# A change to a kernel

A Trainium2 kernel in raw Bass. Each change is traced through the code before it is run; then its result is given, and at the end why.

## The inputs

From the reference program:

~~~python
kernel_name = 'mk_dlrm_tower_d1_rec_r8_702ea5'
~~~

The reference program's inputs, by name, type and shape:

~~~text
r_dense_x: float32 [2048, 128]
ids: int32 [2048, 26]
tbl_0: float32 [1250, 128]
tbl_1: float32 [12500, 128]
tbl_2: float32 [1250, 128]
tbl_3: float32 [125000, 128]
tbl_4: float32 [1250, 128]
tbl_5: float32 [1250, 128]
tbl_6: float32 [1000, 128]
tbl_7: float32 [1000, 128]
tbl_8: float32 [12500, 128]
tbl_9: float32 [1000, 128]
tbl_10: float32 [1000, 128]
tbl_11: float32 [1000, 128]
tbl_12: float32 [1000, 128]
tbl_13: float32 [1250, 128]
tbl_14: float32 [12500, 128]
tbl_15: float32 [1000, 128]
tbl_16: float32 [1000, 128]
tbl_17: float32 [12500, 128]
tbl_18: float32 [12500, 128]
tbl_19: float32 [1000, 128]
tbl_20: float32 [12500, 128]
tbl_21: float32 [1250, 128]
tbl_22: float32 [1000, 128]
tbl_23: float32 [1250, 128]
tbl_24: float32 [1250, 128]
tbl_25: float32 [12500, 128]
W_top1: float32 [479, 512]
b_top1: float32 [512]
W_top2: float32 [512, 256]
b_top2: float32 [256]
W_top3: float32 [256, 1]
~~~

## The kernel

This version passes the check below. Lines that stand in the diff are not repeated here, as marked.

~~~python
from contextlib import ExitStack
import concourse.bass as bass
from concourse import mybir
F32 = mybir.dt.float32
F32R = mybir.dt.float32r
I32 = mybir.dt.int32
ALU = mybir.AluOpType
ACT = mybir.ActivationFunctionType
B, D, F = 2048, 128, 26
NF = F + 1
H1, H2 = 512, 256
P = 128
SLOT = 32
TILE = P
PAIR = 2 * TILE
STEPS = B // PAIR
S4 = P // SLOT
GROUPS = TILE // S4
JB = 7
JS = S4 * JB
GW = 256
SETG = 4
SETS = GROUPS // SETG
N1, N2 = H1 // P, H2 // P
OH_FIELDS = (6, 7, 9, 10, 11, 12, 15)
OH_ROWS = 1000
KT = 8
# ... lines 28 to 36 stand in the diff
OS = NG + 1
# ... lines 38 to 44 stand in the diff
        sb = lambda name, shape, dt=F32: ctx.enter_context(nc.sbuf_tensor(name, shape, dt))
# ... lines 46 to 52 stand in the diff
        w3_sb = sb("w3_sb", [P, N2])
        b1_sb = sb("b1_sb", [P, N1])
# ... lines 55 to 91 stand in the diff
        quad_transposed = sem("quad_transposed")
        quad_h = sem("quad_h")
        quad_l = sem("quad_l")
        x_kept = sem("x_kept")
# ... lines 96 to 102 stand in the diff
        h1_h = sem("h1_h")
        h1_l = sem("h1_l")
        w2_done = sem("w2_done")
        h2_made = sem("h2_made")
        w3_done = sem("w3_done")
        y_made = sem("y_made")
        y_turned = sem("y_turned")
        y_out = sem("y_out")
        block = ctx.enter_context(nc.Block())
        f32 = lambda ap: ap.bitcast(F32)
# ... lines 113 to 123 stand in the diff
            for a in range(2):
                ks = slice(KH * a, KH * (a + 1))
                chunks.append((rows_of[:, ks, :], OH_P, tab[0:OH_P, n, 0, ks, :], tab[0:OH_P, n, 1, ks, :]))
        TAB_CHUNKS = len(chunks)
        for jj in range(JB + 1):
            src = w1_pairs[:, jj, :] if jj < JB else w1_dense
            chunks.append((src, P, w1_sb[:, 0, jj, :], w1_sb[:, 1, jj, :]))
# ... lines 131 to 153 stand in the diff
                    for k in range(QUADS):
                        if not first:
                            pool.wait_ge(quad_transposed, 2 * QUADS * t - 2 * QUADS + QUADS * u + k + 1)
                            pool.sem_inc(room_seen, 1)
                        for v in quad_slots[k]:
                            if v < NG:
                                f = GATHERED[v]
                                pool.indirect_dma_start(
                                    out=rows[u][:, v, :], out_offset=None, in_=gathered[v],
                                    in_offset=bass.IndirectOffsetOnAxis(ap=idx[u][:, f:f + 1], axis=0),
                                ).then_inc(rows_in[u][k], 16)
            gather(0, True)
            with pool.Fori(1, STEPS) as t:
                gather(t, False)
        @block.sync
        def _(sp):
            def load(t, u, first):
                if not first:
                    sp.wait_ge(rows_in[u][QUADS - 1], ROWS_IN[-1] * t)
                sp.dma_start(idx[u][:], ids_t[2 * t + u]).then_inc(idx_in[u], 16)
                if not first:
                    sp.wait_ge(quad_transposed, 2 * QUADS * t - QUADS * (1 - u))
# ... lines 176 to 191 stand in the diff
                    load_ids(t + 1, False)
                spread(t, 0, first)
                if not last:
# ... lines 195 to 206 stand in the diff
            step(STEPS - 1, False, True)
            sp.wait_ge(y_made, STEPS + 1)
            sp.dma_start(out.rearrange("(t p) o -> t (p o)", p=TILE), y_rows[:]).then_inc(y_out, 16)
# ... lines 210 to 390 stand in the diff
                    pe.wait_ge(quad_l, 2 * QUADS * t + m - 1)
                pe.wait_ge(rows_in[u][k], ROWS_IN[k] * t + ROWS_IN[k])
                if XS in quad_slots[k]:
                    pe.wait_ge(x_in[u], 16 * t + 16)
# ... lines 395 to 436 stand in the diff
                    for n in range(N2):
# ... lines 438 to 471 stand in the diff
def kernel(**inputs):
    import numpy as np
    import concourse.bacc as bacc
    from concourse.bass_utils import run_bass_kernel_spmd
    arrays = {name: np.ascontiguousarray(a) for name, a in inputs.items()}
    arrays["ids_oh"] = np.ascontiguousarray(arrays["ids"][:, list(OH_FIELDS)].T)
    w1 = arrays.pop("W_top1")
    pairs = NF * (NF - 1) // 2
    row = np.zeros((NF, NF), np.int64)
    a, b = np.triu_indices(NF, k=1)
    row[a, b] = row[b, a] = np.arange(pairs)
    i, j = np.nonzero(~np.eye(NF, dtype=bool))
    vec = np.array(SLOT_OF)
    laid = np.zeros((S4, SLOT, JB, H1), w1.dtype)
    laid[j // JB, i, j % JB] = w1[row[vec[i], vec[j]]]
    arrays["w1_pairs"] = laid.reshape(P, JB, H1)
    arrays["w1_dense"] = np.ascontiguousarray(w1[pairs:])
    arrays["w2"] = np.ascontiguousarray(arrays.pop("W_top2").reshape(N1, P, H2).transpose(1, 0, 2))
    arrays["w3"] = np.ascontiguousarray(arrays.pop("W_top3").reshape(N2, P).T)
    arrays["b1"] = np.ascontiguousarray(arrays.pop("b_top1").reshape(N1, P).T)
    arrays["b2"] = np.ascontiguousarray(arrays.pop("b_top2").reshape(N2, P).T)
    nc = bacc.Bacc("TRN2", target_bir_lowering=False, num_devices=1)
    ap = {name: nc.dram_tensor(name, a.shape, mybir.dt.from_np(a.dtype), kind="ExternalInput").ap()
          for name, a in arrays.items()}
    out = nc.dram_tensor("y", (B, 1), F32, kind="ExternalOutput").ap()
    tower_kernel(nc, ap["r_dense_x"], ap["ids"], ap["ids_oh"], [ap[f"tbl_{f}"] for f in GATHERED],
                 [ap[f"tbl_{f}"] for f in OH_FIELDS], ap["w1_pairs"], ap["w1_dense"],
                 ap["w2"], ap["w3"], ap["b1"], ap["b2"], out)
    return run_bass_kernel_spmd(nc, [arrays], core_ids=[0]).results[0]["y"]
~~~

## The check

Each version is built for the chip and then run in the instruction-level simulator with its race detector on. The run must end, and the outputs must be finite and agree with the reference within bounds. A version can fail by a data race, a semaphore race, a deadlock, NaN or inf, wrong values, a read of memory that it has not written, or a refusal by the build. The simulator fills memory that was never written with NaN and refuses most reads of bytes that still belong to an earlier tile. The race detector takes semaphore waits and drains, with what follows from them, as order. Queue order serves between TensorE's matmuls and transposes, except in the row-tile case below; on another engine it does not order a compute instruction's write after an earlier compute instruction's read, whatever the distance. It also counts as data races, when nothing orders them, two engines on one PSUM bank and 32-partition quadrant, reads included; two matmuls from different row tiles of one tiling mode into one bank and quadrant; and two Pool instructions in which different Q7 cores both read or both write the same 16 partitions, the cores being counted from each operand's start partition. A wait on an engine's compute instruction covers its earlier compute instructions. Most reads of SBUF or PSUM bytes last written under another tensor's name are refused, padding included.

## Change 1, to the kernel above

~~~diff
--- before.py
+++ after.py
@@ -28,9 +28,13 @@
 OH_P = OH_ROWS // KT
 KH = KT // 2
 NOH = len(OH_FIELDS)
-HALVES = 2 * NOH
 ITEMS = [list(range(i, min(NOH, i + 2))) for i in range(0, NOH, 2)]
 NI = len(ITEMS)
+FILLS = [(i, k, 4 // len(tb)) for i, tb in enumerate(ITEMS) for k in range(0, KT, 4 // len(tb))]
+NFILL = len(FILLS)
+EARLY = 2
+EARLY_T = ITEMS[EARLY - 1][-1] + 1
+FIRST_LATE = next(h for h, f in enumerate(FILLS) if f[0] == EARLY)
 GATHERED = tuple(f for f in range(F) if f not in OH_FIELDS)
 NG = len(GATHERED)
 XS = NG
@@ -38,7 +42,12 @@
 SLOT_OF = GATHERED + (F,) + OH_FIELDS
 QF = 4
 QUADS = (NG + 1) // QF
-assert QUADS * QF == NG + 1 and NI % 2 == 0
+assert QUADS * QF == NG + 1 and NI - EARLY == 2 and NFILL % 2 == 0 and FIRST_LATE == SETS
+LATE = [("fill", FIRST_LATE), ("fill", FIRST_LATE + 1)]
+for _k in range(QUADS):
+    LATE += [("quad", _k)] + ([("fill", FIRST_LATE + 2 + _k)] if FIRST_LATE + 2 + _k < NFILL else [])
+AHEAD = [("fill", h) for h in range(FIRST_LATE)]
+L1_FROM = 2
 def tower_kernel(nc, x, ids, ids_oh, gathered, oh_tables, w1_pairs, w1_dense, w2, w3, b1, b2, out):
     ctx = ExitStack()
     with ctx:
@@ -46,7 +55,8 @@
         ps = lambda name, shape: ctx.enter_context(nc.psum_tensor(name, shape, F32))
         sem = lambda name: ctx.enter_context(nc.semaphore(name))
         ident = sb("ident", [P, P])
-        row_of = sb("row_of", [P, KT], I32)
+        first_row_i = sb("first_row_i", [P, 1], I32)
+        first_row = sb("first_row", [P, 1])
         tab = sb("tab", [P, NOH, 2, KT, D], F32R)
         w1_sb = sb("w1_sb", [P, 2, JB + 1, H1], F32R)
         w2_sb = sb("w2_sb", [P, 2, N1, H2], F32R)
@@ -55,37 +65,41 @@
         b2_sb = sb("b2_sb", [P, N2])
         idx = [sb(f"idx{u}", [P, F], I32) for u in range(2)]
         rows = [sb(f"rows{u}", [P, NG + 1, D]) for u in range(2)]
-        ids_b = sb("ids_b", [P, NOH, PAIR], I32)
-        onehot = [sb(f"onehot{r}", [P, KH, PAIR], F32R) for r in range(2)]
+        ids_b = sb("ids_b", [P, NOH, PAIR])
+        onehot = [sb(f"onehot{r}", [P, 4 * PAIR], F32R) for r in range(2)]
         emb = sb("emb", [P, GROUPS, 2, S4, SLOT], F32R)
-        emb_oh = sb("emb_oh", [P, NOH, TILE])
+        held = [sb("held0", [P, EARLY_T, TILE]),
+                sb("held1", [P, NOH, TILE])]
+        x_held = sb("x_held", [P, 2, S4, GROUPS], F32R)
         xz = sb("xz", [P, 2, 2, S4, GROUPS], F32R)
         gram = [sb(f"gram{u}", [P, JS, GROUPS]) for u in range(2)]
-        zh = sb("zh", [P, 2 * S4, JB, GROUPS], F32R)
-        zl = sb("zl", [P, 2 * S4, JB, GROUPS], F32R)
+        zh = sb("zh", [P, 2, S4, JB, GROUPS], F32R)
+        zl = sb("zl", [P, 2, S4, JB, GROUPS], F32R)
         h1 = sb("h1", [P, N1, PAIR])
         h1h = sb("h1h", [P, N1, PAIR], F32R)
         h1l = sb("h1l", [P, N1, PAIR], F32R)
-        h2 = sb("h2", [P, N2, PAIR])
+        h2 = h1[:, 0:N2, :]
         y_sb = sb("y_sb", [P, 2 * STEPS])
         y_rows = sb("y_rows", [2 * STEPS, TILE])
+        turn = [nc.dram_tensor(f"turn{u}", (S4, SLOT, S4, JB * GROUPS), F32).ap() for u in range(2)]
         ps_t = [ps(f"ps_t{i}", [P, QF, TILE]) for i in range(2)]
         ps_g = [ps(f"ps_g{i}", [P, SETG, GW]) for i in range(2)]
         ps_m = [ps(f"ps_m{i}", [P, 2, PAIR]) for i in range(2)]
         consts_made = sem("consts_made")
         small_in = sem("small_in")
-        chunk_in = [sem(f"chunk_in{r}") for r in range(4)]
+        chunk_in = [sem(f"chunk_in{r}") for r in range(3)]
         chunk_h = sem("chunk_h")
         chunk_l = sem("chunk_l")
         pads_zeroed = sem("pads_zeroed")
         room_seen = sem("room_seen")
         idx_in = [sem(f"idx_in{u}") for u in range(2)]
         ids_in = sem("ids_in")
+        ids_less = sem("ids_less")
         x_in = [sem(f"x_in{u}") for u in range(2)]
         rows_in = [[sem(f"rows_in{u}_{k}") for k in range(QUADS)] for u in range(2)]
         onehot_made = sem("onehot_made")
         onehot_used = sem("onehot_used")
-        item_h = sem("item_h")
+        item_out = sem("item_out")
         item_l = sem("item_l")
         held_h = sem("held_h")
         held_l = sem("held_l")
@@ -96,7 +110,8 @@
         set_done = sem("set_done")
         set_h = sem("set_h")
         set_moved = sem("set_moved")
-        gram_spread = [sem(f"gram_spread{u}") for u in range(2)]
+        gram_out = [sem(f"gram_out{u}") for u in range(2)]
+        z_in = [sem(f"z_in{u}") for u in range(2)]
         z_h = sem("z_h")
         z_l = sem("z_l")
         w1_done = sem("w1_done")
@@ -113,11 +128,9 @@
         x_t = x.rearrange("(t p) d -> t p d", p=TILE)
         ids_t = ids.rearrange("(t p) f -> t p f", p=TILE)
         quad_slots = [range(k * QF, (k + 1) * QF) for k in range(QUADS)]
-        SPREADS = 16 * S4 * S4
         ROWS_IN = [16 * sum(v < NG for v in quad_slots[k]) for k in range(QUADS)]
-        ORDER = [w for k in range(max(NI, QUADS)) for w in
-                 ([("item", k)] if k < NI else []) + ([("quad", k)] if k < QUADS else [])]
-        item_fills = [2 * ITEMS[i][-1] + 2 for i in range(NI)]
+        fills_to = [max(h for h, f in enumerate(FILLS) if f[0] == i) + 1 for i in range(NI)]
+        ends_item = {n - 1: i for i, n in enumerate(fills_to)}
         chunks = []
         for n in range(NOH):
             rows_of = oh_tables[n].rearrange("(p k) d -> p k d", k=KT)
@@ -131,23 +144,26 @@
         for a in range(2):
             cs = slice(a * N1 // 2, (a + 1) * N1 // 2)
             chunks.append((w2[:, cs, :], P, w2_sb[:, 0, cs, :], w2_sb[:, 1, cs, :]))
-        flat = [t[:].rearrange("p a b -> p (a b)") for t in (h1, gram[0], gram[1])]
-        stages = [flat[0][:, 0:512], flat[0][:, 512:1024], flat[1][:, 0:512], flat[2][:, 0:512]]
+        STAGES = [t[:].rearrange("p a b -> p (a b)")[:, 0:512] for t in (h1, gram[0], gram[1])]
+        NS = len(STAGES)
         def staged(c):
-            src, parts, hi, _ = chunks[c]
-            at = stages[c % 4][0:parts, :]
+            _, parts, hi, _ = chunks[c]
+            at = STAGES[c % NS][0:parts, :]
             return at if len(hi.shape) == 2 else at.rearrange("p (a b) -> p a b", a=hi.shape[1])
-        def by_vector(part, slots):
-            return emb[:, :, part, :, slots.start:slots.stop].rearrange("p g s f -> p f g s")
+        def by_vector(part, a, b):
+            return emb[:, :, part, :, a:b].rearrange("p g s f -> p f g s")
         def grouped(ap):
             return ap.rearrange("p f (g s) -> p f g s", s=S4)
+        def columns(h):
+            _, _, kb = FILLS[h]
+            return onehot[h % 2][0:OH_P, :].rearrange("p (k n b) -> p k n b", k=kb, b=PAIR)
         @block.gpsimd
         def _(pool):
             nc.gpsimd.memset(ident[:], 0.0).then_inc(consts_made, 1)
             pool.wait_ge(consts_made, 1)
             nc.gpsimd.affine_select(out=ident[:], in_=ident[:], compare_op=ALU.not_equal, fill=1.0, base=0,
                                     pattern=[[-1, P]], channel_multiplier=1).then_inc(consts_made, 1)
-            nc.gpsimd.iota(row_of[:], pattern=[[1, KT]], base=0, channel_multiplier=KT).then_inc(consts_made, 1)
+            nc.gpsimd.iota(first_row_i[:], pattern=[[1, 1]], base=0, channel_multiplier=-KT).then_inc(consts_made, 1)
             def gather(t, first):
                 for u in range(2):
                     pool.wait_ge(idx_in[u], 16 * t + 16)
@@ -176,16 +192,20 @@
                 sp.dma_start(rows[u][:, XS, :], x_t[2 * t + u]).then_inc(x_in[u], 16)
             def load_ids(t, first):
                 if not first:
-                    sp.wait_ge(onehot_made, HALVES * t)
-                sp.dma_start(ids_b[:], ids_oh[:, bass.ts(t, PAIR)].partition_broadcast(P)).then_inc(ids_in, 16)
+                    sp.wait_ge(onehot_made, NFILL * t)
+                sp.dma_start(ids_b[:].bitcast(I32), ids_oh[:, bass.ts(t, PAIR)].partition_broadcast(P)
+                             ).then_inc(ids_in, 16)
             def spread(t, u, first):
+                sp.wait_ge(set_moved, 2 * SETS * t + SETS * (u + 1))
+                for s in range(S4):
+                    sp.dma_start(turn[u][:, :, s, :].rearrange("q i c -> i q c"),
+                                 gram[u][SLOT * s:SLOT * (s + 1), :, :].rearrange("i (q j) g -> i q (j g)", q=S4)
+                                 ).then_inc(gram_out[u], 16)
                 if not first and u == 0:
                     sp.wait_ge(w1_done, 2 * t)
-                sp.wait_ge(set_moved, 2 * SETS * t + SETS * (u + 1))
-                for s in range(S4):
-                    for q in range(S4):
-                        sp.dma_start(f32(zl[SLOT * q:SLOT * (q + 1), S4 * u + s, :, :]),
-                                     gram[u][SLOT * s:SLOT * (s + 1), JB * q:JB * (q + 1), :]).then_inc(gram_spread[u], 16)
+                sp.wait_ge(gram_out[u], 16 * S4 * t + 16 * S4)
+                sp.dma_start(f32(zl[:, u]).rearrange("p s j g -> p (s j g)"),
+                             turn[u].rearrange("q i s c -> (q i) (s c)")).then_inc(z_in[u], 16)
             def step(t, first, last):
                 if not last:
                     load(t + 1, 0, False)
@@ -195,12 +215,13 @@
                     load(t + 1, 1, False)
                 spread(t, 1, first)
             load(0, 0, True)
-            load(0, 1, True)
             load_ids(0, True)
             for c, (src, _, _, _) in enumerate(chunks):
-                if c >= 4:
-                    sp.wait_ge(chunk_l, c - 3)
-                sp.dma_start(staged(c), src).then_inc(chunk_in[c % 4], 16)
+                if c >= NS:
+                    sp.wait_ge(chunk_l, c - NS + 1)
+                sp.dma_start(staged(c), src).then_inc(chunk_in[c % NS], 16)
+                if c == NS:
+                    load(0, 1, True)
             step(0, True, False)
             with sp.Fori(1, STEPS - 1) as t:
                 step(t, False, False)
@@ -210,181 +231,256 @@
             sp.wait_ge(y_out, 16)
         @block.scalar
         def _(act):
-            for dst, src in ((b1_sb, b1), (b2_sb, b2), (w3_sb, w3)):
-                act.dma_start(dst[:], src).then_inc(small_in, 16)
-            for c, (_, _, hi, _) in enumerate(chunks):
-                act.wait_ge(chunk_in[c % 4], 16 * (c // 4 + 1))
-                nc.scalar.copy(hi, staged(c)).then_inc(chunk_h, 1)
-            act.wait_ge(chunk_l, len(chunks))
-            act.wait_ge(small_in, 48)
+            def chunk(c):
+                act.wait_ge(chunk_in[c % NS], 16 * (c // NS + 1))
+                nc.scalar.copy(chunks[c][2], staged(c)).then_inc(chunk_h, 1)
+            def less(t):
+                act.wait_ge(ids_in, 16 * t + 16)
+                nc.scalar.activation(ids_b[:], ids_b[:].bitcast(I32), ACT.Identity,
+                                     bias=first_row[:, 0:1]).then_inc(ids_less, 1)
             def item(t, i):
-                act.wait_ge(onehot_used, HALVES * t + item_fills[i])
+                act.wait_ge(onehot_used, NFILL * t + fills_to[i])
                 a, n = ITEMS[i][0], len(ITEMS[i])
-                nc.scalar.copy(emb_oh[:, a:a + n, :], ps_m[i % 2][:, 0:n, TILE:PAIR])
-                nc.scalar.copy(by_vector(0, slice(OS + a, OS + a + n)),
-                               grouped(ps_m[i % 2][:, 0:n, 0:TILE])).then_inc(item_h, 1)
+                nc.scalar.copy(held[1][:, a:a + n, :], ps_m[i % 2][:, 0:n, TILE:PAIR])
+                src = ps_m[i % 2][:, 0:n, 0:TILE]
+                if i < EARLY:
+                    nc.scalar.copy(held[0][:, a:a + n, :], src).then_inc(item_out, 1)
+                else:
+                    nc.scalar.copy(by_vector(0, OS + a, OS + a + n), grouped(src)).then_inc(item_out, 1)
+            def unhold(t, u):
+                act.wait_ge(item_out, NI * t + (NI if u else EARLY))
+                n = held[u].shape[1]
+                nc.scalar.copy(by_vector(0, OS, OS + n), grouped(held[u][:])).then_inc(held_h, 1)
             def quad(t, u, k):
                 m = QUADS * u + k
                 act.wait_ge(quad_transposed, 2 * QUADS * t + m + 1)
-                nc.scalar.copy(by_vector(0, slice(QF * k, QF * (k + 1))), grouped(ps_t[m % 2][:])).then_inc(quad_h, 1)
-            def move_sets(t, u, first):
-                for c in range(SETS):
-                    act.wait_ge(set_done, 2 * SETS * t + SETS * u + c + 1)
-                    if c == 0 and not first:
-                        act.wait_ge(gram_spread[u], SPREADS * t)
-                    for s in range(S4):
-                        ss = slice(SLOT * s, SLOT * (s + 1))
-                        last = nc.scalar.activation(
-                            gram[u][ss, 0:NF, SETG * c:SETG * (c + 1)].rearrange("p j g -> p g j"),
-                            ps_g[c % 2][ss, :, JS * s:JS * s + NF], ACT.Copy, scale=0.5)
-                    last.then_inc(set_h, 1)
+                nc.scalar.copy(by_vector(0, QF * k, QF * (k + 1)), grouped(ps_t[m % 2][:])).then_inc(quad_h, 1)
+            def move_set(t, u, c, first):
+                act.wait_ge(set_done, 2 * SETS * t + SETS * u + c + 1)
+                if c == 0 and not first:
+                    act.wait_ge(gram_out[u], 16 * S4 * t)
+                for s in range(S4):
+                    ss = slice(SLOT * s, SLOT * (s + 1))
+                    last = nc.scalar.activation(
+                        gram[u][ss, 0:NF, SETG * c:SETG * (c + 1)].rearrange("p j g -> p g j"),
+                        ps_g[c % 2][ss, :, JS * s:JS * s + NF], ACT.Copy, scale=0.5)
+                last.then_inc(set_h, 1)
             def split_z(t, u):
-                act.wait_ge(gram_spread[u], SPREADS * t + SPREADS)
-                us = slice(S4 * u, S4 * (u + 1))
-                nc.scalar.copy(zh[:, us], f32(zl[:, us])).then_inc(z_h, 1)
-            def layer1(t):
-                for n in range(N1):
-                    act.wait_ge(w1_done, 2 * t + n // 2 + 1)
+                act.wait_ge(z_in[u], 16 * t + 16)
+                nc.scalar.copy(zh[:, u], f32(zl[:, u])).then_inc(z_h, 1)
+            def layer1(t, bank):
+                act.wait_ge(w1_done, 2 * t + bank + 1)
+                for i in range(2):
+                    n = 2 * bank + i
                     for to in (h1, h1h):
-                        last = nc.scalar.activation(to[:, n, :], ps_m[n // 2][:, n % 2, :], ACT.Relu,
-                                                    bias=b1_sb[:, n:n + 1])
+                        last = nc.scalar.activation(to[:, n, :], ps_m[bank][:, i, :], ACT.Relu, bias=b1_sb[:, n:n + 1])
                     last.then_inc(h1_h, 1)
             def layer2(t):
                 act.wait_ge(w2_done, t + 1)
                 for n in range(N2):
                     last = nc.scalar.activation(h2[:, n, :], ps_m[0][:, n, :], ACT.Relu, bias=b2_sb[:, n:n + 1])
                 last.then_inc(h2_made, 1)
-            def step(t, first):
+            def step(t, first, last):
                 if not first:
                     act.wait_ge(set_done, 2 * SETS * t)
                     act.wait_ge(x_kept, 2 * t)
-                    act.wait_ge(held_l, t)
-                for what, k in ORDER:
-                    item(t, k) if what == "item" else quad(t, 0, k)
-                if not first:
-                    split_z(t - 1, 1)
-                    layer1(t - 1)
-                move_sets(t, 0, first)
-                if not first:
-                    layer2(t - 1)
+                    act.wait_ge(held_l, 2 * t)
+                    unhold(t, 0)
+                for what, k in (AHEAD if first else []) + LATE:
+                    if what == "quad":
+                        quad(t, 0, k)
+                    elif k in ends_item:
+                        item(t, ends_item[k])
+                        if first and k == FIRST_LATE - 1:
+                            unhold(t, 0)
+                    if first and what == "fill" and k >= 4:
+                        for c in range(TAB_CHUNKS + (k - 4), min(len(chunks), TAB_CHUNKS + k - 3)):
+                            chunk(c)
+                if first:
+                    act.wait_ge(chunk_l, len(chunks))
+                for c in range(SETS):
+                    if c == L1_FROM and not first:
+                        split_z(t - 1, 1)
+                    move_set(t, 0, c, first)
+                    if c == L1_FROM + 2 and not first:
+                        layer1(t - 1, 0)
+                if not first:
+                    layer1(t - 1, 1)
                 act.wait_ge(x_kept, 2 * t + 1)
-                nc.scalar.copy(by_vector(0, slice(OS, NF)), grouped(emb_oh[:])).then_inc(held_h, 1)
+                unhold(t, 1)
                 for k in range(QUADS):
                     quad(t, 1, k)
-                move_sets(t, 1, first)
+                if not first:
+                    layer2(t - 1)
+                if not last:
+                    less(t + 1)
+                for c in range(SETS):
+                    move_set(t, 1, c, first)
+                    if not last and c - 1 in ends_item:
+                        if ends_item[c - 1] == 0:
+                            act.wait_ge(held_l, 2 * t + 2)
+                        item(t + 1, ends_item[c - 1])
+                if not last:
+                    item(t + 1, EARLY - 1)
                 split_z(t, 0)
-            step(0, True)
-            with act.Fori(1, STEPS) as t:
-                step(t, False)
+            for dst, src in ((b1_sb, b1), (b2_sb, b2), (w3_sb, w3)):
+                act.dma_start(dst[:], src).then_inc(small_in, 16)
+            act.wait_ge(consts_made, 4)
+            less(0)
+            for c in range(TAB_CHUNKS):
+                chunk(c)
+            act.wait_ge(small_in, 48)
+            step(0, True, False)
+            with act.Fori(1, STEPS - 1) as t:
+                step(t, False, False)
+            step(STEPS - 1, False, True)
             split_z(STEPS - 1, 1)
-            layer1(STEPS - 1)
+            layer1(STEPS - 1, 0)
+            layer1(STEPS - 1, 1)
             layer2(STEPS - 1)
         @block.vector
         def _(dve):
-            nc.vector.memset(f32(emb[:, :, :, :, NF:SLOT].rearrange("p g h s f -> p (g h s) f")), 0.0)
-            for c, (_, _, hi, lo) in enumerate(chunks):
+            def chunk(c):
                 dve.wait_ge(chunk_h, c + 1)
+                _, _, hi, lo = chunks[c]
                 nc.vector.tensor_tensor(lo, staged(c), f32(hi), ALU.subtract).then_inc(chunk_l, 1)
-            for u in range(2):
-                nc.vector.memset(gram[u][:, NF:JS, :], 0.0).then_inc(pads_zeroed, 1)
-            dve.wait_ge(consts_made, 3)
             def fill(t, h, first):
-                n, a = h // 2, h % 2
+                i, k0, kb = FILLS[h]
                 if h == 0:
-                    dve.wait_ge(ids_in, 16 * t + 16)
+                    dve.wait_ge(ids_less, t + 1)
                 if h >= 2 or not first:
-                    dve.wait_ge(onehot_used, HALVES * t + h - 1)
-                for k in range(KH):
-                    last = nc.vector.tensor_scalar(onehot[h % 2][0:OH_P, k, :], ids_b[0:OH_P, n, :],
-                                                   row_of[0:OH_P, KH * a + k:KH * a + k + 1], None, ALU.is_equal)
+                    dve.wait_ge(onehot_used, NFILL * t + h - 1)
+                for k in range(kb):
+                    a, n = ITEMS[i][0], len(ITEMS[i])
+                    last = nc.vector.tensor_scalar(columns(h)[:, k], ids_b[0:OH_P, a:a + n, :], float(k0 + k), None,
+                                                   ALU.is_equal)
                 last.then_inc(onehot_made, 1)
             def item(t, i):
-                dve.wait_ge(item_h, NI * t + i + 1)
-                a, n = ITEMS[i][0], len(ITEMS[i])
-                slots = slice(OS + a, OS + a + n)
-                nc.vector.tensor_tensor(by_vector(1, slots), grouped(ps_m[i % 2][:, 0:n, 0:TILE]),
-                                        f32(by_vector(0, slots)), ALU.subtract).then_inc(item_l, 1)
+                dve.wait_ge(item_out, NI * t + i + 1)
+                a, n = OS + ITEMS[i][0], OS + ITEMS[i][-1] + 1
+                nc.vector.tensor_tensor(by_vector(1, a, n), grouped(ps_m[i % 2][:, 0:n - a, 0:TILE]),
+                                        f32(by_vector(0, a, n)), ALU.subtract).then_inc(item_l, 1)
+            def unhold(t, u):
+                dve.wait_ge(held_h, 2 * t + u + 1)
+                n = held[u].shape[1]
+                nc.vector.tensor_tensor(by_vector(1, OS, OS + n), grouped(held[u][:]), f32(by_vector(0, OS, OS + n)),
+                                        ALU.subtract).then_inc(held_l, 1)
             def quad(t, u, k):
                 m = QUADS * u + k
-                slots = slice(QF * k, QF * (k + 1))
+                a, n = QF * k, QF * (k + 1)
                 dve.wait_ge(quad_h, 2 * QUADS * t + m + 1)
-                nc.vector.tensor_tensor(by_vector(1, slots), grouped(ps_t[m % 2][:]), f32(by_vector(0, slots)),
+                nc.vector.tensor_tensor(by_vector(1, a, n), grouped(ps_t[m % 2][:]), f32(by_vector(0, a, n)),
                                         ALU.subtract).then_inc(quad_l, 1)
-            def keep_x(t, u, first):
+            def keep_x(t, u):
                 dve.wait_ge(quad_l, 2 * QUADS * t + QUADS * (u + 1))
-                if u == 0 and not first:
+                to = xz[:, :, 1] if u else x_held[:]
+                nc.vector.tensor_copy(to.rearrange("p h s g -> p g h s"), f32(emb[:, :, :, :, XS])).then_inc(x_kept, 1)
+            def unhold_x(t, first):
+                if not first:
                     dve.wait_ge(w1_done, 2 * t)
-                nc.vector.tensor_copy(xz[:, :, u].rearrange("p h s g -> p g h s"),
-                                      f32(emb[:, :, :, :, XS])).then_inc(x_kept, 1)
-            def move_sets(t, u):
-                for c in range(SETS):
-                    dve.wait_ge(set_h, 2 * SETS * t + SETS * u + c + 1)
-                    for s in range(S4):
-                        ss = slice(SLOT * s, SLOT * (s + 1))
-                        to = gram[u][ss, 0:NF, SETG * c:SETG * (c + 1)].rearrange("p j g -> p g j")
-                        last = nc.vector.tensor_tensor(to, ps_g[c % 2][ss, :, JS * (S4 + s):JS * (S4 + s) + NF], to, ALU.add)
-                    last.then_inc(set_moved, 1)
+                dve.wait_ge(x_kept, 2 * t + 1)
+                nc.vector.tensor_copy(xz[:, :, 0], f32(x_held[:]))
+            def move_set(t, u, c):
+                dve.wait_ge(set_h, 2 * SETS * t + SETS * u + c + 1)
+                for s in range(S4):
+                    ss = slice(SLOT * s, SLOT * (s + 1))
+                    to = gram[u][ss, 0:NF, SETG * c:SETG * (c + 1)].rearrange("p j g -> p g j")
+                    last = nc.vector.tensor_tensor(to, ps_g[c % 2][ss, :, JS * (S4 + s):JS * (S4 + s) + NF], to, ALU.add)
+                last.then_inc(set_moved, 1)
             def split_z(t, u):
                 dve.wait_ge(z_h, 2 * t + u + 1)
-                us = slice(S4 * u, S4 * (u + 1))
-                nc.vector.tensor_tensor(zl[:, us], f32(zl[:, us]), f32(zh[:, us]), ALU.subtract).then_inc(z_l, 1)
-            def layer1(t):
-                for n in range(N1):
+                nc.vector.tensor_tensor(zl[:, u], f32(zl[:, u]), f32(zh[:, u]), ALU.subtract).then_inc(z_l, 1)
+            def layer1(t, bank):
+                for n in range(2 * bank, 2 * bank + 2):
                     dve.wait_ge(h1_h, N1 * t + n + 1)
                     nc.vector.tensor_tensor(h1l[:, n, :], h1[:, n, :], f32(h1h[:, n, :]), ALU.subtract).then_inc(h1_l, 1)
             def keep_y(t):
                 dve.wait_ge(w3_done, t + 1)
                 nc.vector.tensor_copy(y_sb[:, bass.ts(t, 2)], ps_m[1][:, 0, 0:2]).then_inc(y_made, 1)
-            def step(t, first):
-                filled = 0
-                for what, k in ORDER:
-                    if what == "item":
-                        until = min(HALVES, item_fills[k] + 2)
-                        for h in range(filled, until):
-                            fill(t, h, first)
-                        filled = until
-                        item(t, k)
-                    else:
+            def step(t, first, last):
+                if first:
+                    fill(t, 0, True)
+                    fill(t, 1, True)
+                else:
+                    unhold(t, 0)
+                for what, k in (AHEAD if first else []) + LATE:
+                    if what == "quad":
                         quad(t, 0, k)
-                if not first:
-                    split_z(t - 1, 1)
-                    layer1(t - 1)
-                keep_x(t, 0, first)
-                move_sets(t, 0)
-                dve.wait_ge(held_h, t + 1)
-                nc.vector.tensor_tensor(by_vector(1, slice(OS, NF)), grouped(emb_oh[:]),
-                                        f32(by_vector(0, slice(OS, NF))), ALU.subtract).then_inc(held_l, 1)
+                        continue
+                    if k + 2 < NFILL:
+                        fill(t, k + 2, first)
+                    if k in ends_item and k >= FIRST_LATE:
+                        item(t, ends_item[k])
+                    if first and k == FIRST_LATE - 1:
+                        unhold(t, 0)
+                    if first and k >= 4:
+                        for c in range(TAB_CHUNKS + (k - 4), min(len(chunks), TAB_CHUNKS + k - 3)):
+                            chunk(c)
+                keep_x(t, 0)
+                if first:
+                    for u in range(2):
+                        nc.vector.memset(gram[u][:, NF:JS, :], 0.0)
+                for c in range(SETS):
+                    if c == L1_FROM and not first:
+                        split_z(t - 1, 1)
+                    move_set(t, 0, c)
+                    if c == L1_FROM + 2 and not first:
+                        layer1(t - 1, 0)
+                if not first:
+                    layer1(t - 1, 1)
+                unhold_x(t, first)
+                unhold(t, 1)
                 for k in range(QUADS):
                     quad(t, 1, k)
-                keep_x(t, 1, first)
-                if not first:
-                    keep_y(t - 1)
-                move_sets(t, 1)
+                keep_x(t, 1)
+                if not last:
+                    fill(t + 1, 0, False)
+                    fill(t + 1, 1, False)
+                for c in range(SETS):
+                    move_set(t, 1, c)
+                    if c == 0 and not first:
+                        keep_y(t - 1)
+                    if not last and c > 0:
+                        fill(t + 1, c + 1, False)
+                if not last:
+                    fill(t + 1, FIRST_LATE + 1, False)
                 split_z(t, 0)
-            step(0, True)
-            with dve.Fori(1, STEPS) as t:
-                step(t, False)
+            nc.vector.memset(f32(emb[:, :, :, :, NF:SLOT].rearrange("p g h s f -> p (g h s) f")), 0.0
+                             ).then_inc(pads_zeroed, 1)
+            dve.wait_ge(consts_made, 3)
+            nc.vector.tensor_copy(first_row[:], first_row_i[:]).then_inc(consts_made, 1)
+            for c in range(TAB_CHUNKS):
+                chunk(c)
+            step(0, True, False)
+            with dve.Fori(1, STEPS - 1) as t:
+                step(t, False, False)
+            step(STEPS - 1, False, True)
             split_z(STEPS - 1, 1)
-            layer1(STEPS - 1)
+            layer1(STEPS - 1, 0)
+            layer1(STEPS - 1, 1)
             keep_y(STEPS - 1)
             dve.wait_ge(y_turned, 1)
             nc.vector.tensor_copy(y_rows[:].rearrange("t (g s) -> t s g", s=S4),
                                   ps_t[0][0:2 * STEPS, 0, :].rearrange("t (s g) -> t s g", s=S4)).then_inc(y_made, 1)
         @block.tensor
         def _(pe):
-            def item(t, i, first):
-                if i >= 2:
-                    pe.wait_ge(item_l, NI * t + i - 1)
-                for n, tb in enumerate(ITEMS[i]):
-                    for a in range(2):
-                        h = 2 * tb + a
-                        pe.wait_ge(onehot_made, HALVES * t + h + 1)
-                        for k in range(KH):
-                            for part in range(2):
-                                last = nc.tensor.matmul(ps_m[i % 2][:, n, :], tab[0:OH_P, tb, part, KH * a + k, :],
-                                                        onehot[h % 2][0:OH_P, k, :],
-                                                        start=(a, k, part) == (0, 0, 0), stop=(a, k, part) == (1, KH - 1, 1))
-                        last.then_inc(onehot_used, 1)
+            def fill(t, h, first):
+                i, k0, kb = FILLS[h]
+                if h == 0 and not first:
+                    pe.wait_ge(h2_made, t - 1)
+                if i == 1 and h == fills_to[0] and not first:
+                    pe.wait_ge(y_made, t - 1)
+                if i >= 2 and h == fills_to[i - 1]:
+                    pe.wait_ge(item_out, NI * t + i - 1)
+                pe.wait_ge(onehot_made, NFILL * t + h + 1)
+                for k in range(kb):
+                    for n, tb in enumerate(ITEMS[i]):
+                        for part in range(2):
+                            last = nc.tensor.matmul(ps_m[i % 2][:, n, :], tab[0:OH_P, tb, part, k0 + k, :],
+                                                    columns(h)[:, k, n, :], start=(k0, k, n, part) == (0, 0, 0, 0),
+                                                    stop=(k0 + k, n, part) == (KT - 1, len(ITEMS[i]) - 1, 1),
+                                                    skip_group_check=True)
+                last.then_inc(onehot_used, 1)
             def quad(t, u, k, first):
                 m = QUADS * u + k
                 if m >= 2 or not first:
@@ -395,42 +491,44 @@
                 for i, v in enumerate(quad_slots[k]):
                     last = nc.tensor.transpose(ps_t[m % 2][:, i, :], rows[u][:, v, :], ident[:])
                 last.then_inc(quad_transposed, 1)
-            def products(t, u, first):
-                pe.wait_ge(quad_l, 2 * QUADS * t + QUADS * (u + 1))
-                if u == 0:
-                    pe.wait_ge(item_l, NI * t + NI)
-                else:
-                    pe.wait_ge(held_l, t + 1)
-                for c in range(SETS):
-                    if c >= 2 or u == 1 or not first:
-                        pe.wait_ge(set_moved, 2 * SETS * t + SETS * u + c - 1)
-                    for i in range(SETG):
-                        g = SETG * c + i
-                        last = nc.tensor.matmul(ps_g[c % 2][:, i, 0:2 * S4 * JS],
-                                                emb[:, g, 0].rearrange("p s f -> p (s f)"),
-                                                emb[:, g, :, :, 0:JS].rearrange("p h s f -> p (h s) f"),
-                                                start=True, stop=True)
-                    last.then_inc(set_done, 1)
-            def three(to, w, cols, blocks):
-                terms = [(w[:, wp, b, cols], v[vp]) for wp, vp in ((0, 0), (0, 1), (1, 0)) for b, v in enumerate(blocks)]
-                for n, (lhs, rhs) in enumerate(terms):
-                    last = nc.tensor.matmul(to, lhs, rhs, start=n == 0, stop=n == len(terms) - 1)
-                return last
-            def layer1(t):
-                pe.wait_ge(z_l, 2 * t + 2)
-                pe.wait_ge(x_kept, 2 * t + 2)
-                blocks = [(zh[:, :, jj, :], zl[:, :, jj, :]) for jj in range(JB)]
-                blocks.append([xz[:, h].rearrange("p u s g -> p (u s g)") for h in range(2)])
-                for n in range(N1):
-                    last = three(ps_m[n // 2][:, n % 2, :], w1_sb, slice(P * n, P * (n + 1)), blocks)
-                    if n % 2:
+            def products(t, u, c, first):
+                if c == 0:
+                    pe.wait_ge(quad_l, 2 * QUADS * t + QUADS * (u + 1))
+                    pe.wait_ge(held_l, 2 * t + u + 1)
+                    if u == 0:
+                        pe.wait_ge(item_l, (NI - EARLY) * t + NI - EARLY)
+                if c >= 2 or u == 1 or not first:
+                    pe.wait_ge(set_moved, 2 * SETS * t + SETS * u + c - 1)
+                for i in range(SETG):
+                    g = SETG * c + i
+                    last = nc.tensor.matmul(ps_g[c % 2][:, i, 0:2 * S4 * JS],
+                                            emb[:, g, 0].rearrange("p s f -> p (s f)"),
+                                            emb[:, g, :, :, 0:JS].rearrange("p h s f -> p (h s) f"),
+                                            start=True, stop=True)
+                last.then_inc(set_done, 1)
+            def terms(w, blocks, n):
+                cols = slice(P * n, P * (n + 1))
+                return [(w[:, wp, b, cols], v[vp]) for wp, vp in ((0, 0), (0, 1), (1, 0)) for b, v in enumerate(blocks)]
+            z_blocks = [[v[:, :, :, jj, :].rearrange("p u s g -> p (u s) g") for v in (zh, zl)] for jj in range(JB)]
+            z_blocks.append([xz[:, h].rearrange("p u s g -> p (u s g)") for h in range(2)])
+            L1 = [(n, i, *lr) for n in range(N1) for i, lr in enumerate(terms(w1_sb, z_blocks, n))]
+            per_block = len(L1) // N1
+            def layer1(t, part, parts):
+                if part == 0:
+                    pe.wait_ge(z_l, 2 * t + 2)
+                    pe.wait_ge(x_kept, 2 * t + 2)
+                for n, i, lhs, rhs in L1[part * len(L1) // parts:(part + 1) * len(L1) // parts]:
+                    last = nc.tensor.matmul(ps_m[n // 2][:, n % 2, :], lhs, rhs, start=i == 0, stop=i == per_block - 1)
+                    if n % 2 and i == per_block - 1:
                         last.then_inc(w1_done, 1)
-            def layer2(t):
-                pe.wait_ge(h1_l, N1 * t + N1)
-                for n in range(N2):
-                    last = three(ps_m[0][:, n, :], w2_sb, slice(P * n, P * (n + 1)),
-                                 [(h1h[:, c, :], h1l[:, c, :]) for c in range(N1)])
-                last.then_inc(w2_done, 1)
+            def layer2(t, n):
+                if n == 0:
+                    pe.wait_ge(h1_l, N1 * t + N1)
+                tt = terms(w2_sb, [(h1h[:, c, :], h1l[:, c, :]) for c in range(N1)], n)
+                for i, (lhs, rhs) in enumerate(tt):
+                    last = nc.tensor.matmul(ps_m[0][:, n, :], lhs, rhs, start=i == 0, stop=i == len(tt) - 1)
+                if n == N2 - 1:
+                    last.then_inc(w2_done, 1)
             def layer3(t):
                 pe.wait_ge(h2_made, t + 1)
                 for u in range(2):
@@ -438,34 +536,39 @@
                         last = nc.tensor.matmul(ps_m[1][:, 0, u:u + 1], h2[:, n, TILE * u:TILE * (u + 1)],
                                                 w3_sb[:, n:n + 1], start=n == 0, stop=n == N2 - 1)
                 last.then_inc(w3_done, 1)
-            def step(t, first):
-                for what, k in ORDER:
-                    if what == "item":
-                        if k == 1 and not first:
-                            pe.wait_ge(quad_l, 2 * QUADS * t)
-                        item(t, k, first)
+            def step(t, first, last):
+                for what, k in (AHEAD if first else []) + LATE:
+                    if what == "quad":
+                        quad(t, 0, k, first)
                     else:
-                        quad(t, 0, k, first)
-                if not first:
-                    pe.wait_ge(item_l, NI * t + NI)
-                    layer1(t - 1)
-                products(t, 0, first)
-                if not first:
-                    layer2(t - 1)
+                        if first and FILLS[k][1] == 0:
+                            pe.wait_ge(chunk_l, 2 * ITEMS[FILLS[k][0]][-1] + 2)
+                        fill(t, k, True)
+                for c in range(SETS):
+                    if c >= L1_FROM and not first:
+                        layer1(t - 1, c - L1_FROM, SETS - L1_FROM)
+                    products(t, 0, c, first)
                 for k in range(QUADS):
                     quad(t, 1, k, first)
-                if not first:
-                    layer3(t - 1)
-                products(t, 1, first)
+                    if k in (1, 2) and not first:
+                        layer2(t - 1, k - 1)
+                for c in range(SETS):
+                    products(t, 1, c, first)
+                    if c == 0 and not first:
+                        layer3(t - 1)
+                    if not last:
+                        fill(t + 1, c, first)
             pe.wait_ge(consts_made, 3)
-            pe.wait_ge(pads_zeroed, 2)
+            pe.wait_ge(pads_zeroed, 1)
             pe.wait_ge(small_in, 48)
+            step(0, True, False)
             pe.wait_ge(chunk_l, len(chunks))
-            step(0, True)
-            with pe.Fori(1, STEPS) as t:
-                step(t, False)
-            layer1(STEPS - 1)
-            layer2(STEPS - 1)
+            with pe.Fori(1, STEPS - 1) as t:
+                step(t, False, False)
+            step(STEPS - 1, False, True)
+            layer1(STEPS - 1, 0, 1)
+            for n in range(N2):
+                layer2(STEPS - 1, n)
             layer3(STEPS - 1)
             pe.wait_ge(y_made, STEPS)
             nc.tensor.transpose(ps_t[0][0:2 * STEPS, 0, :], y_sb[:], ident[:]).then_inc(y_turned, 1)
~~~

### Trace

1. The diff by hunk.
- Constants: `FILLS`, `NFILL`, `EARLY`, `LATE` and `AHEAD` replace `HALVES` and `ORDER`.
- Buffers: `first_row`, `held[0..1]`, `x_held` and DRAM `turn[u]` are new. `ids_b` becomes F32, `h2` aliases `h1[:, 0:2]`, and there are three staging slots.
- Semaphores: `ids_less`, `item_out`, `gram_out`, `z_in` are new.
- Pool: `iota` of −8·p.
- SP: the spread goes through `turn`; `load(0, 1)` moves into the chunk loop.
- ACT, DVE, PE: early fills of step t+1 run inside step t, W1/W2 chunks move into step 0, `layer1` is split, and the gram pad memset moves into DVE step 0.

2. Constants. NOH=7, ITEMS=[0,1],[2,3],[4,5],[6]. Items 0 to 2 have kb=2 and 4 fills each; item 3 has kb=4 and 2 fills. NFILL=14, FIRST_LATE=8=SETS, QUADS=20/4=5, so the assert holds. `fills_to`=[4,8,12,14] and `ends_item`={3:0, 7:1, 11:2, 13:3}. LATE is f8, f9, q0, f10, q1, f11, q2, f12, q3, f13, q4. TAB_CHUNKS=14; there are 14+8+2=24 chunks.

3. Are all chunks consumed? Fill k≥4 takes `range(14+k-4, min(24, 14+k-3))`, which is chunk k+10. Then k=4..13 gives 14..23, all ten. SP issues chunk c after `chunk_l >= c-2`. ACT `chunk(14)` follows fill 4 in its list, and DVE `chunk(14)` follows `fill(0, 6)`, which needs `onehot_used >= 5` (PE fills 0..4). PE fill 4 needs `chunk_l >= 8`, met by the 14 prologue chunks. SP finishes the chunks before `step(0)`, and the chunks depend only on step-0 fills and quads, whose loads are already issued. No cycle forms.

4. One-hot pipeline. DVE step 0 runs fills 0, 1, then k+2 up to 13. At the end of step t it runs `fill(t+1, 0..1)`, c+1=2..8 for c=1..7, then 9. Step t≥1 runs 10..13 from k=8..11. Each waits `onehot_used >= 14t+h-1`. DVE `fill(t+1, 9)` needs PE fill 7, issued after `products(t,1,7)`. DVE `fill(t+1, 8)` follows `move_set(1,7)` and needs PE fill 6. PE `products(1,c)` needs `set_moved` of c−2, which DVE passes before `fill(c-1)`, needing PE fill c−3, already issued. The counts close.

5. `ids_b` in place. `less(t)` waits `ids_in >= 16t+16`; `load_ids(t+1)` waits `onehot_made >= 14(t+1)`, covering the last DVE read. The DVE wait at h==0 covers `less`. The writer is SP under the name `ids_b`, and `first_row` is covered by `consts_made >= 4`. The value id−8p compared with k0+k matches `(p k)` rows. The int32 read with fp32 output stays below 1000.

6. PSUM groups in a fill. `ps_m[i]` is [P,2,256] fp32, one bank. Only `(0,0,0,0)` starts, so the n=1 columns find clear bits and overwrite. The Trainium skill, "PSUM — Partial Sum Buffer", gives this idiom for disjoint columns.

7. Does PE overwrite `ps_m` before it is drained?
- Fill 8 (`ps_m[0]`) waits `item_out >= 4t+1`, ACT's read of item 0; DVE does not read early items.
- Fill 12 waits `4t+2`, item 1.
- `layer1(t-1)` part 0 at c=2 follows `products(t,0,0)`, which waited `item_l >= 2t+2`: DVE, and through `item_out` ACT, are done with both banks.
- `layer2` waits `h1_l >= 4t+4`, which follows ACT's `h1_h`.
- `layer3` into `ps_m[1]` follows the same wait.

8. The early fills of step t+1. PE calls `fill(t + 1, c, first)`, so inside the argument is T=t+1. At h=0 the line is `pe.wait_ge(h2_made, t - 1)`, that is `h2_made >= T-1 = t`. The last reader of `ps_m[0]` is ACT `layer2(t-1)`, which raises `h2_made` to t. For t=1: the wait is ≥1, `layer2(0)` gives 1. For t=6: ≥6, given by `layer2(5)`. At h=4, `y_made >= t` matches `keep_y(t-1)`, placed at DVE c=0. Both counts agree. For t=0 the waits are skipped; the prior readers, items 2 and 3 of step 0, are covered by `item_l >= 2` in `products(0,0,0)`.

9. `held` reuse. ACT `item(t+1, 0)` writes `held[1]` and `held[0]` after `held_l >= 2t+2`, DVE's second unhold, which follows ACT's own read through `held_h`. Items 2 and 3 of step t write `held[1][4:7]` after `held_l >= 2t` at step start. ACT `unhold(t,0)` writes `emb` after `set_done >= 16t` and `x_kept >= 2t`. ACT `unhold(t,1)` follows `move_set(0,7)`'s `set_done` wait and `x_kept >= 2t+1`. Its own wait on `item_out` orders the read after the copies. These reuses are closed.

10. `h2` aliasing `h1`. ACT `layer2` writes `h1[:,0:2]` after `w2_done`, which follows `h1_l >= 4t+4`. ACT `layer1(t,0)` overwrites it after `w1_done`, a later PE instruction than `layer3(t-1)`'s read. Staging in `h1` ends with `chunk_l >= 24`.

11. `xz`. `unhold_x` writes `xz[:,:,0]` after `w1_done >= 2t`; `keep_x(t,1)` comes later on DVE and inherits that wait. PE `layer1` waits `x_kept >= 2t+2`, which covers the earlier unincremented copy. `keep_x(t+1,0)` overwrites `x_held` after `quad_l` waits on later DVE instructions, covering the read.

12. The moved pad memset. `nc.vector.memset(gram[u][:, NF:JS, :], 0.0)` writes flat columns 864..895, outside the staging range 0..511, and has no increment. Its reader is the spread DMA, after `set_moved >= 8`, a later DVE instruction. That wait covers it. The removed `pads_zeroed` count is adjusted to 1.

13. Staging in `gram`. ACT `move_set(0,0,0)` follows `act.wait_ge(chunk_l, len(chunks))`, so DVE's last staged reads are done.

14. Spread through DRAM. Four DMAs raise `gram_out[u]` to 64(t+1); both waiters (SP at 64t+64, ACT at 64t) use full totals. Is ACT's wait ordered before the next increments? Those need `set_moved`, which follows ACT's `move_set`. Is `turn[u]` rewritten while the previous read is in flight? The writes wait only `set_moved >= 16t+8(u+1)`. For u=0, ACT's `split_z(t-1,0)` waited `z_in[0] >= 16t` before its step-t sets. For u=1, `split_z(t-1,1)` sits at c=2 of step t. Both precede the `set_h` increments behind that wait. `zl[:,u]` is overwritten after `w1_done >= 2t`, inherited for u=1. PE's `w1_done` reaches 2t in part 5, needing only `z_l >= 2t`. The layout gives partition (q i), free (s, j, g), as `zl` expects; the pad partitions carry zero products.

15. `layer1` placement. L1 has 96 terms, 16 per part. Bank 0 ends at term 47, part 2, c=4, before `products(0,4)`. ACT reads it after `move_set(0,4)`. Bank 1 ends at c=7. ACT `split_z(t-1,1)` at c=2 needs SP `spread(t-1,1)`, which needs only step t−1 work. SP `load(t+1,0)`, then `spread(t,0)` and `load(t+1,1)` wait on work of step t or earlier, none dependent on later SP work.

16. Space per partition, in bytes: tab 57344, w1 32768, w2 8192, rows 20480, emb 32768, ids_b 7168, onehot 8192, held 5632, x_held 1024, xz 2048, gram 7168, zh and zl 14336, h1/h1h/h1l 12288, ident, y_rows 1024, idx 208, small about 110. The total is about 210750 against roughly 212992 usable. Growth over the passing version is 3072 for `held[0]` and `x_held`, less 2048 for `h2`: about 1 KiB, leaving about 2.2 KiB.

17. Weighing. No unordered pair, count mismatch or cycle was found. The riskiest new access is the rewrite of `turn[u]` and `ps_m[0]` by early work, closed by ACT's `z_in` wait and `pe.wait_ge(h2_made, t - 1)`. The remaining exposure is the thin SBUF margin and the int32 activation input at build. The forecast is a pass.

Verdict before the run: it passes the check (chance of passing: 62 in 100).

### Result

The version passed the check.

## Why change 1 passed

A near version failed with a data race:

~~~text
RaceCondition: Single-core race (core 0)
READ(held0) without proper synchronization with prior op WRITE(held0) which is Activation instruction #117, but this READ is only synchronized with Activation instructions through #111.
Prior Instruction I-695 : ACT TensorCopy out=[dt.float32@held0_set+256:[[512, 128], [1, 256]]] in=[dt.float32@ps_m1_set:[[512, 128], [256, 2], [1, 128]]]  update:S[item_out]++1
Current Instruction I-710 : ACT TensorCopy wait:S[held_l]>=R[Activation_tmp_706] out=[dt.float32r@emb_set+20:[[8192, 128], [1, 4], [256, 32], [32, 4]]] in=[dt.float32@held0_set:[[512, 128], [1, 512]]]  update:S[held_h]++1
~~~

From that version to this one:

~~~diff
--- before.py
+++ after.py
@@ -249,6 +249,5 @@
                     nc.scalar.copy(by_vector(0, OS + a, OS + a + n), grouped(src)).then_inc(item_out, 1)
             def unhold(t, u):
-                if isinstance(t, int) and t == 0 and u == 0:
-                    act.wait_ge(item_out, EARLY)
+                act.wait_ge(item_out, NI * t + (NI if u else EARLY))
                 n = held[u].shape[1]
                 nc.scalar.copy(by_vector(0, OS, OS + n), grouped(held[u][:])).then_inc(held_h, 1)
~~~

The easiest place to break is ACT reading `held[0]` just after writing it. `item(t + 1, EARLY - 1)` fills `held[0][:, 2:4, :]` at the end of step t, and `unhold(t + 1, 0)` reads it first in the next step. The check counts semaphore waits, not ACT queue order, as order here. The Trainium skill, "VectorE: DVE Perf Modes", says the compiler also wants a semaphore for a same-engine read after write; for this ScalarE copy the chip effect is not run.

The closing line is `act.wait_ge(item_out, NI * t + (NI if u else EARLY))`. For t=1, u=0 it needs 6: four items of step 0 plus two early ones. The step's opening waits on `set_done`, `x_kept` and `held_l` do not reach that copy, and DVE skips early items.

The near version waited only at t=0. I-695 writes `held0_set+256` from `ps_m1_set`, which is item 1. I-710 reads all 512 elements under a register-valued `held_l` wait, so it is inside the loop, likely its first trip.

Before the change, the ACT read of `emb_oh` was covered by the chain `item_h`, `item_l`, `set_done`. The same chain, through `item_out`, still covers `held[1]`. The simulator pass settles nothing about the chip.

The trace in hindsight. Step 9 decided it: "Its own wait on `item_out` orders the read after the copies". It gave no count (4t+2 for u=0, 4t+4 for u=1). Step 17 named `turn[u]` and `ps_m[0]` as riskiest, while the near version's run points to `held[0]`.

Step 14 is false in "needing only `z_l >= 2t`". `layer1(t - 1)` also waits `x_kept >= 2t`, `products(t, 0, 0)`, issued ahead of its first part, waits on `quad_l`, `held_l` and `item_l`, and the products issued between its parts wait on `set_moved`.

Step 16's sum recounts to 210744 bytes. The pass settles both open doubts for the build: the SBUF margin and the int32 activation input.

To carry over. When work is pulled a step early and parked in a buffer that the same engine writes and later reads, check that the read is ordered after the write on every trip, loop trips included: by a wait on the writer's semaphore at the right count, a drain, or a chain through another engine that covers the write. A chain through another engine that covered the old buffer may not cover the new one.
